# A change to a kernel

A Trainium2 kernel in raw Bass. Each change is traced through the code before it is run; then its result is given, and at the end why.

## The inputs

From the reference program:

~~~python
kernel_name = 'mk_decoder_postln_d2_seqx_r4_e1c7a7'
~~~

The reference program's inputs, by name, type and shape:

~~~text
x: float32 [8, 256, 256]
ctx_1024: float32 [8, 120, 256]
mask_BxSxS2_ik0: int32 [8, 256, 120]
L0_attn_W_Q: float32 [16, 64, 256]
L0_attn_W_K: float32 [16, 64, 256]
L0_attn_W_V: float32 [16, 64, 256]
L0_attn_W_O: float32 [16, 256, 64]
L0_xattn_W: float32 [256, 256]
L0_xattn_b: float32 [256]
L0_ffn_gate_w: float32 [256, 8]
L0_ffn_dense_1_w: float32 [8, 1024, 256]
L0_ffn_dense_1_b: float32 [8, 1024]
L0_ffn_dense_2_w: float32 [8, 256, 512]
L0_ffn_dense_2_b: float32 [8, 256]
L1_attn_Wq: float32 [256, 256]
L1_attn_Wk: float32 [256, 256]
L1_attn_Wv: float32 [256, 256]
L1_attn_gate_w: float32 [256, 256]
L1_attn_gate_b: float32 [256]
L1_attn_p_w: float32 [256, 256]
L1_attn_p_b: float32 [256]
L1_attn_out_w: float32 [256, 256]
L1_attn_out_b: float32 [256]
L1_attn_clock_w: float32 [256, 16]
L1_attn_clock_b: float32 [16]
L1_attn_ln1_g: float32 [256]
L1_attn_ln1_b: float32 [256]
L1_attn_ln2_g: float32 [256]
L1_attn_ln2_b: float32 [256]
L1_attn_mlp_w1: float32 [256, 1024]
L1_attn_mlp_b1: float32 [1024]
L1_attn_mlp_w2: float32 [1024, 256]
L1_attn_mlp_b2: float32 [256]
L1_xattn_Wq: float32 [256, 256]
L1_xattn_Wk: float32 [256, 256]
L1_xattn_Wv: float32 [256, 256]
L1_xattn_Wp: float32 [256, 256]
L1_xattn_bp: float32 [256]
L1_ffn_W_r: float32 [256, 256]
L1_ffn_W_k: float32 [256, 256]
L1_ffn_W_v: float32 [256, 256]
L1_ffn_mu_r: float32 [256]
L1_ffn_mu_k: float32 [256]
~~~

## The kernel

This version passes the check below. Parts that the changes do not touch are left out, as marked.

~~~python
import concourse.bass as bass
from concourse import mybir
from contextlib import ExitStack
import numpy as np
F32 = mybir.dt.float32
I32 = mybir.dt.int32
U32 = mybir.dt.uint32
ALU = mybir.AluOpType
ACT = mybir.ActivationFunctionType
AX = mybir.AxisListType
B, S, D = 8, 256, 256
S2 = 120
P = 128
KD = D // P
GB = 2
G = B // GB
GT = GB * S
NT = GT // P
TILES = B * S // P
# ... lines 20 to 23 left out
NE, FF = 8, 512
# ... lines 25 to 27 left out
SLOT_TILES = 2 * B * S // P + NE - 1
# ... lines 29 to 34 left out
class Memory:
# ... lines 36 to 44 left out
    def sem(self, name):
        s = self.free.pop() if self.free else self.ctx.enter_context(self.nc.semaphore(name))
        self.used.append(s)
        return s
# ... lines 49 to 60 left out
class Norm:
    def __init__(self, mem, name, y=None, product=True, turned=True):
        self.stats = mem.sem(f"{name}_stats")
        self.rstd = mem.sem(f"{name}_rstd")
        self.normed = mem.sem(f"{name}_normed")
        if product:
            self.product = mem.sem(f"{name}_product")
            self.added = mem.sem(f"{name}_added")
        if turned:
            self.turned = mem.sem(f"{name}_turned")
            self.copied = mem.sem(f"{name}_copied")
# ... lines 72 to 98 left out
        if t >= 2:
            pe.wait_ge(n.copied, NT * g + t - 1)
        for k in range(KD):
            last = pe.transpose(banks[t % 2][:, k * P:(k + 1) * P], rows(t)[:, k * P:(k + 1) * P], ident)
        last.then_inc(n.turned, 1)
def norm_copy(act, g, n, banks, out):
    for t in range(NT):
        act.wait_ge(n.turned, NT * g + t + 1)
        act.activation(out(t), banks[t % 2][:, 0:D].rearrange("p (k n) -> p k n", k=KD),
                       ACT.Copy).then_inc(n.copied, 1)
def load_expert(sp, dram, keep, e):
    w1, w2, b1, b2 = keep["experts"]
    done = keep["expload"][e % EARLY]
    sp.dma_start(w1[:, e * W1:(e + 1) * W1].rearrange("p (k n) -> p k n", k=KD),
                 dram["w1"].rearrange("e (k p) n -> e p k n", p=P)[e]).then_inc(done, 16)
    sp.dma_start(w2[:, e * W2:(e + 1) * W2].rearrange("p (k n) -> p k n", k=FC),
                 dram["w2"].rearrange("e (k p) n -> e p k n", p=P)[e]).then_inc(done, 16)
    sp.dma_start(b2[:, e * D:(e + 1) * D], dram["b2"][e:e + 1, :].to_broadcast([P, D])).then_inc(done, 16)
def attention_layers(nc, dram, memory, keep):
    with ExitStack() as ctx:
        sb = memory.take
        bank = memory.bank
        sem = memory.sem
        w1, w2, b1, b2 = keep["experts"]
        ident = keep["ident"]
        wq, wk, wv = (sb([P, KD, E0]) for _ in range(3))
        wo = sb([P, PAIRS0, D])
        wx = sb([P, KD, D])
        bx = sb([P, KD])
        gate_w = sb([P, KD, NE])
        minus_half, eps = sb([P, NT]), sb([P, NT])
        mask0 = sb([P, CAUSAL])
        xg, xt = sb([P, NT, D]), sb([P, KD, GT])
        qt, kt = sb([P, PAIRS0, GT]), sb([P, PAIRS0, GT])
        v = sb([P, NT, E0])
        SLOTS0 = 4
        prob = sb([P, SLOTS0, 2, CAUSAL])
        mx, negmax, rowsum, inv = (sb([P, SLOTS0, 2, 2]) for _ in range(4))
        memory.mark = max(memory.mark, keep["behind"])
        OH = 2 * NT
        turning = sb([P, 2 * OH * P])
        probt = cut(turning, 0, (2, 2, CAUSAL))
        ohlow, ohhigh = cut(turning, 0, (OH, P)), cut(turning, OH * P, (OH, P))
        zt = sb([P, PAIRS0, GT])
        x1, x1t = sb([P, NT, D]), sb([P, KD, GT])
        mem, memt = sb([S2, GB, D]), sb([P, KD, GB, S2])
        maski, maskf = sb([P, NT, S2], I32), sb([P, NT, S2])
        qx = sb([P, KD, GT])
        probx, probxt = sb([P, NT, S2]), sb([S2, NT, P])
        mxx, negx, sumx, invx = (sb([P, NT]) for _ in range(4))
        x2t = sb([P, KD, GT])
        score8, top8 = sb([P, NT, NE]), sb([P, NT, 8])
        at8 = sb([P, NT, 8], U32)
        gd, ge, gq = (sb([P, NT]) for _ in range(3))
        lane, earlier, ones = sb([P, P]), sb([P, P]), sb([P, P])
        token, expert, number = sb([P, TILES]), sb([P, NT, NE]), sb([P, SLOT_TILES])
        both, running = sb([P, NT, NE]), sb([P, TILES + 1, NE])
        picked, high = sb([P, 2, NT, NE]), sb([P, 2, NT])
        code, low = sb([P, 2, TILES]), sb([P, 2, TILES])
        length, end, spare = sb([P, NE]), sb([P, NE]), sb([P, NE])
        passed = sb([P, SLOT_TILES, NE - 1])
        owner, column = sb([P, SLOT_TILES]), sb([P, SLOT_TILES])
        index, table = sb([P, 1]), sb([P, P])
        ROUND = 1.5 * 2 ** 23
        REGION = B * S // P
        qweights, kweights, vweights = (sem(f"a_{n}weights") for n in "qkv")
        weights, xloaded, loaded, const, rowsout = (sem(f"a_{n}") for n in ("weights", "xloaded", "loaded", "const", "rowsout"))
        chunk, ev_act, ev_dve = sem("chunk"), sem("ev_act"), sem("ev_dve")
        scores, shifted, exped, probs = sem("scores"), sem("shifted"), sem("exped"), sem("probs")
        tposed, tcopied, heads, zcopied = sem("tposed"), sem("tcopied"), sem("heads"), sem("zcopied")
        xmm, qxr, masked, inverted = sem("xmm"), sem("qxr"), sem("masked"), sem("inverted")
        xlogit, xshift, xexp, xtp, xtc = (sem(n) for n in ("xlogit", "xshift", "xexp", "xtp", "xtc"))
        gmm, gread, gdiff, gexp = sem("gmm"), sem("gread"), sem("gdiff"), sem("gexp")
        tables, chosen, counted, ranked = sem("tables"), sem("chosen"), sem("counted"), sem("ranked")
        hotlow, hothigh, placed, gathered, selected, sourced = (sem(n) for n in ("hotlow", "hothigh", "placed", "tabled", "selected", "sourced"))
        n1, n2 = Norm(memory, "n1"), Norm(memory, "n2")
        UNITS = GB * PAIRS0
        SCORES = ((0, 1), (6, 7))
        turned = memory.psum[:, 1024:2048].rearrange("p (b n) -> p b n", b=2)[:, :, 0:CAUSAL]
        QK = 2 * PAIRS0
        VC = NT * (E0 // 512)
        NCH = QK + VC
        HALF = NCH // 2
        LOADS = 3 + GB
        TURN1, QUERIES, LOGITS, TURNX, SUMS, TURN2, GATE = 3, 5, 7, 10, 12, 15, 17
        CHOOSE, COUNT, RANK = 19, 21, 23
        block = ctx.enter_context(nc.Block())
        def tok(t):
            return slice(t * P, (t + 1) * P)
        def x2(g, t):
            return keep["x"][:, NT * g + t, :]
        @block.sync
        def _(sp):
            def load_x(g):
                sp.dma_start(xt[:, :, :], dram["xt"].rearrange("(k p) n -> p k n", p=P)[:, :, bass.ts(g, GT)]).then_inc(xloaded, 16)
            def load_rest(g):
                sp.dma_start(xg[:, :, :], dram["x"].rearrange("(g t p) n -> g p t n", p=P, t=NT)[g]).then_inc(loaded, 16)
                sp.dma_start(maski[:, :, :], dram["mask"].rearrange("(g t p) n -> g p t n", p=P, t=NT)[g]).then_inc(loaded, 16)
                sp.dma_start(mem[:, :, :], dram["ctx"].rearrange("(g b) s n -> g s b n", b=GB)[g]).then_inc(loaded, 16)
                for b in range(GB):
                    sp.dma_start(memt[:, :, b, :], dram["ctxt"].rearrange("(g b) (k p) s -> g b p k s", b=GB, p=P)[g, b]).then_inc(loaded, 16)
            load_x(0)
            for dst, src, done in ((wq, dram["wq0"], qweights), (wk, dram["wk0"], kweights), (wv, dram["wv0"], vweights),
                                   (wo, dram["wo0"], weights), (wx, dram["wx0"], weights), (gate_w, dram["gate"], weights)):
                sp.dma_start(dst[:, :, :], src.rearrange("(k p) n -> p k n", p=P)).then_inc(done, 16)
            sp.dma_start(bx[:, :], dram["bx0"]).then_inc(weights, 16)
            load_rest(0)
            for g in range(G):
                if g + 1 < G:
                    sp.wait_ge(chunk, NCH * g + NCH)
                    load_x(g + 1)
                else:
                    sp.wait_ge(zcopied, UNITS * G)
                    sp.dma_start(b1[:, :, :], dram["b1"].rearrange("p (e c) -> p e c", e=NE)).then_inc(keep["b1load"], 16)
                    for e in range(EARLY):
                        load_expert(sp, dram, keep, e)
                for t in range(NT):
                    sp.wait_ge(n2.normed, NT * g + t + 1)
                    sp.dma_start(dram["x2"].rearrange("(i p) n -> i p n", p=P)[NT * g + t], x2(g, t)).then_inc(rowsout, 16)
                if g + 1 < G:
                    sp.wait_ge(n1.added, NT * g + NT)
                    sp.wait_ge(masked, g + 1)
                    sp.wait_ge(xlogit, NT * g + NT)
                    sp.wait_ge(n2.product, NT * g + NT)
                    load_rest(g + 1)
            sp.wait_ge(rowsout, 16 * NT * G)
        @block.gpsimd
        def _(pool):
            pool.memset(ident[:, :], 0.0)
            pool.memset(mask0[:, :], 0.0)
            pool.memset(minus_half[:, :], -0.5)
            pool.memset(eps[:, :], EPS)
            pool.drain()
            pool.affine_select(out=ident[:, :], in_=ident[:, :], compare_op=ALU.not_equal, fill=1.0, base=0,
                               pattern=[[-1, P]], channel_multiplier=1)
            for c in (0, S):
                pool.affine_select(out=mask0[:, c:c + P], in_=mask0[:, c:c + P], compare_op=ALU.is_ge,
                                   fill=-1e10, base=0, pattern=[[-1, P]], channel_multiplier=1)
            pool.drain()
            pool.nop().then_inc(const, 1)
            pool.memset(earlier[:, :], 1.0)
            pool.memset(ones[:, :], 1.0)
            for v, pattern, step in ((lane, [[1, P]], 0), (number, [[1, SLOT_TILES]], 0), (token, [[P, TILES]], 1), (index, [[1, 1]], 1)):
                pool.iota(v[:, :], pattern=pattern, base=0, channel_multiplier=step, allow_small_or_imprecise_dtypes=True)
            pool.iota(expert[:, :, :], pattern=[[0, NT], [1, NE]], base=0, channel_multiplier=0,
                      allow_small_or_imprecise_dtypes=True)
            pool.drain()
            pool.affine_select(out=earlier[:, :], in_=earlier[:, :], compare_op=ALU.is_ge, fill=0.0, base=-1,
                               pattern=[[1, P]], channel_multiplier=-1)
            pool.drain()
            pool.nop().then_inc(tables, 1)
            def one_hot(n, both_parts=True):
                r, t = n % 2, n // 2
                if n >= OH:
                    pool.wait_ge(placed, n - OH + 1)
                pool.tensor_scalar(ohlow[:, n % OH, :], lane[:, :], low[:, r, t:t + 1], None, ALU.is_equal).then_inc(hotlow, 1)
                if both_parts:
                    pool.tensor_scalar(ohhigh[:, n % OH, :], lane[:, :], code[:, r, t:t + 1], token[:, t:t + 1],
                                       ALU.is_equal, ALU.mult).then_inc(hothigh, 1)
            for g in range(G):
# ... lines 259 to 265 left out
                if g == G - 1:
                    pool.wait_ge(ranked, G - 1)
                    pool.wait_ge(heads, UNITS * G)
                    for n in range(OH):
                        one_hot(n)
                norm_rstd(pool, g, n1, eps[:, :], minus_half[:, :])
                if g == G - 1:
                    for n in range(OH, 2 * OH):
                        one_hot(n)
                norm_rstd(pool, g, n2, eps[:, :], minus_half[:, :])
            for n in range(2 * OH, 3 * OH):
                one_hot(n)
            pool.wait_ge(ranked, G)
            for n in range(3 * OH, 4 * OH):
                one_hot(n, both_parts=False)
        @block.tensor
        def _(pe):
# ... lines 283 to 310 left out
                if j >= 1:
                    pe.wait_ge(tcopied, UNITS * g + j)
                for n in range(2):
                    for k, c in enumerate((0, P, S)):
                        last = pe.transpose(bank[2 + n][:, k * P:(k + 1) * P],
                                            prob[:, j % SLOTS0, n, c:c + P], ident[:, :])
                last.then_inc(tposed, 1)
            def unit_heads(g, j):
                b, m = j // PAIRS0, j % PAIRS0
                pe.wait_ge(tcopied, UNITS * g + j + 1)
                if j >= 2:
                    pe.wait_ge(zcopied, UNITS * g + j - 1)
                for k, queries, probs_of in ((0, slice(0, S), slice(0, S)), (1, slice(P, S), slice(S, S + P))):
                    for n in range(2):
                        h = 2 * m + n
                        last = pe.matmul(bank[4 + j % 2][DH0 * n:DH0 * n + DH0, queries], v[:, 2 * b + k, h * DH0:(h + 1) * DH0],
                                         probt[:, j % 2, n, probs_of], start=k == 0, stop=k == 1)
                last.then_inc(heads, 1)
            def turn(g, n, rows, banks):
                for t in range(NT):
                    pe.wait_ge(n.normed, NT * g + t + 1)
                    if t >= 2:
                        pe.wait_ge(n.copied, NT * g + t - 1)
                    for k in range(KD):
                        last = pe.transpose(bank[banks[t % 2]][:, tok(k)], rows(t)[:, tok(k)], ident[:, :])
                    last.then_inc(n.turned, 1)
            def tail_queries(g):
                pe.wait_ge(n1.copied, NT * g + NT)
                for c in range(KD):
                    for k in range(KD):
                        last = pe.matmul(bank[4 + c][:, :], wx[:, k, tok(c)], x1t[:, k, :], start=k == 0, stop=k == KD - 1)
                    last.then_inc(xmm, 1)
            def tail_logits(g):
                pe.wait_ge(qxr, KD * g + KD)
                pe.wait_ge(loaded, 16 * LOADS * (g + 1))
                for t in range(NT):
                    if t >= 2:
                        pe.wait_ge(xshift, NT * g + t - 1)
                    for k in range(KD):
                        last = pe.matmul(bank[6 + t % 2][:, 0:S2], qx[:, k, tok(t)], memt[:, k, t // 2, :],
                                         start=k == 0, stop=k == KD - 1)
                    last.then_inc(xlogit, 1)
            def tail_turn(g):
                for t in range(NT):
                    pe.wait_ge(xexp, NT * g + t + 1)
                    if t >= 2:
                        pe.wait_ge(xtc, NT * g + t - 1)
                    pe.transpose(bank[2 + t % 2][0:S2, 0:P], probx[:, t, :], ident[:, :]).then_inc(xtp, 1)
            def tail_sums(g):
                for t in range(NT):
                    pe.wait_ge(xtc, NT * g + t + 1)
                    if t >= 2:
                        pe.wait_ge(n2.added, NT * g + t - 1)
                    pe.matmul(bank[4 + t % 2][:, 0:D], probxt[:, t, :], mem[:, t // 2, :],
                              start=True, stop=True).then_inc(n2.product, 1)
            def tail_gate(g):
                pe.wait_ge(xtc, NT * g + NT)
                for t in range(NT):
                    pe.wait_ge(n2.copied, NT * g + t + 1)
                    for k in range(KD):
                        last = pe.matmul(bank[2][:, t * NE:(t + 1) * NE], x2t[:, k, tok(t)], gate_w[:, k, :],
                                         start=k == 0, stop=k == KD - 1)
                last.then_inc(gmm, 1)
            def count(g):
                pe.wait_ge(chosen, g + 1)
                if g == 0:
                    pe.wait_ge(tables, 1)
                pe.wait_ge(xtc, NT * g + NT)
                pe.matmul(bank[3][:, 0:NT * NE], earlier[:, :], both[:, :, :].rearrange("p t e -> p (t e)"), start=True, stop=False)
                last = pe.matmul(bank[3][:, 0:NT * NE], ones[:, :], running[:, NT * g:NT * (g + 1), :].rearrange("p t e -> p (t e)"),
                                 start=False, stop=True)
# ... lines 382 to 389 stand in the diff
                              start=n == 0, stop=n == 4 * OH - 1).then_inc(placed, 1)
            pe.wait_ge(const, 1)
            for c in range(NCH):
                project(0, c)
            for g in range(G):
                pe.wait_ge(ev_act, HALF * (g + 1))
                pe.wait_ge(ev_dve, HALF * (g + 1))
                if g >= 1:
                    pe.wait_ge(n2.copied, NT * g)
                    pe.wait_ge(n2.added, NT * g)
                    pe.wait_ge(gread, g)
                    pe.wait_ge(ranked, g)
                for i in range(UNITS + 4):
                    if i < UNITS:
                        unit_scores(g, i)
                    if 3 <= i < UNITS + 3:
                        unit_turn(g, i - 3)
                    if i >= 4:
                        unit_heads(g, i - 4)
                pe.wait_ge(zcopied, UNITS * g + UNITS)
                if g == 0:
                    pe.wait_ge(weights, 4 * 16)
                for t in range(NT):
                    if t >= 2:
                        pe.wait_ge(n1.added, NT * g + t - 1)
                    for m in range(PAIRS0):
                        last = pe.matmul(bank[6 + t % 2][:, 0:D], zt[:, m, tok(t)], wo[:, m, :],
                                         start=m == 0, stop=m == PAIRS0 - 1)
                    last.then_inc(n1.product, 1)
                if g == G - 1:
                    place(0)
                for c in range(NCH + 1):
                    if c == TURN1:
                        turn(g, n1, lambda t: x1[:, t, :], (2, 3))
                    if c == QUERIES:
                        tail_queries(g)
                    if c == LOGITS:
                        pe.wait_ge(n1.added, NT * g + NT)
                        tail_logits(g)
                    if c == TURNX:
                        tail_turn(g)
                    if c == SUMS:
                        tail_sums(g)
                    if c == TURN2:
                        if g == G - 1:
                            place(OH)
                        pe.wait_ge(xshift, NT * g + NT)
                        turn(g, n2, lambda t: x2(g, t), (6, 7))
# ... lines 438 to 446 stand in the diff
            pe.wait_ge(gathered, 1)
            pe.wait_ge(selected, 1)
            pe.matmul(bank[1][:, 0:SLOT_TILES], table[:, :], passed[:, :, 0], start=True, stop=True).then_inc(sourced, 1)
        def target(c):
            if c < QK:
                return (qt if c < PAIRS0 else kt)[:, c % PAIRS0, :]
            c -= QK
            return v[:, c // 2, (c % 2) * 512:(c % 2 + 1) * 512]
        @block.scalar
        def _(act):
            def leave(g, c):
                act.wait_ge(chunk, NCH * g + c + 1)
                act.activation(target(c), bank[c % 2][:, :], ACT.Copy).then_inc(ev_act, 1)
            def rows_copy(g, n, banks, out):
                for t in range(NT):
                    act.wait_ge(n.turned, NT * g + t + 1)
                    act.activation(out[:, :, tok(t)], bank[banks[t % 2]][:, 0:D].rearrange("p (k n) -> p k n", k=KD),
                                   ACT.Copy).then_inc(n.copied, 1)
            for c in range(0, NCH, 2):
                leave(0, c)
            for g in range(G):
                for i in range(UNITS + 5):
                    if i < UNITS:
                        act.wait_ge(shifted, UNITS * g + i + 1)
                        for n in range(2):
                            for t in range(2):
                                c = slice(t * P, t * P + P * (t + 1))
                                last = act.activation(prob[:, i % SLOTS0, n, c], prob[:, i % SLOTS0, n, c], ACT.Exp,
                                                      bias=negmax[:, i % SLOTS0, n, t:t + 1], scale=DH0 ** -0.5,
                                                      accum_out=rowsum[:, i % SLOTS0, n, t:t + 1])
                        last.then_inc(exped, 1)
                    j = i - 5
                    if 0 <= j < UNITS:
                        b, m = j // PAIRS0, j % PAIRS0
                        act.wait_ge(heads, UNITS * g + j + 1)
                        act.activation(zt[:, m, b * S:(b + 1) * S], bank[4 + j % 2][:, 0:S], ACT.Copy).then_inc(zcopied, 1)
                if g == 0:
                    act.wait_ge(weights, 4 * 16)
                for c in range(NCH + 1):
                    if c == TURN1:
                        rows_copy(g, n1, (2, 3), x1t)
                    if c == QUERIES:
                        act.wait_ge(xmm, KD * g + 1)
                        act.activation(qx[:, 0, :], bank[4][:, :], ACT.Identity, bias=bx[:, 0:1]).then_inc(qxr, 1)
                    if c == LOGITS:
                        for t in range(NT):
                            act.wait_ge(xshift, NT * g + t + 1)
                            act.activation(probx[:, t, :], probx[:, t, :], ACT.Exp, bias=negx[:, t:t + 1],
                                           accum_out=sumx[:, t:t + 1]).then_inc(xexp, 1)
                    if c == TURNX:
                        for t in range(NT):
                            act.wait_ge(xtp, NT * g + t + 1)
                            act.activation(probxt[:, t, :], bank[2 + t % 2][0:S2, 0:P], ACT.Copy).then_inc(xtc, 1)
                    if c == TURN2:
                        rows_copy(g, n2, (6, 7), x2t)
                    if c == GATE:
                        act.wait_ge(gdiff, g + 1)
                        act.activation(ge[:, :], gd[:, :], ACT.Exp).then_inc(gexp, 1)
                    if c < NCH and c % 2 == 0 and g + 1 < G:
                        leave(g + 1, c)
        @block.vector
        def _(dve):
            def leave(g, c):
                dve.wait_ge(chunk, NCH * g + c + 1)
                dve.tensor_copy(target(c), bank[c % 2][:, :]).then_inc(ev_dve, 1)
            def choose(g):
                tiles = slice(NT * g, NT * (g + 1))
                if g == 0:
                    dve.wait_ge(tables, 1)
                    dve.memset(running[:, 0, :], 0.0)
                dve.drain()
                for r in range(2):
                    dve.tensor_tensor(keep["chosen"][:, r, tiles, :], expert[:, :, :],
                                      keep["at"][:, tiles, r:r + 1].to_broadcast([P, NT, NE]), ALU.is_equal)
# ... lines 521 to 526 left out
            def rank(g):
# ... lines 528 to 533 left out
                place, at = keep["rank"][:, :, tiles], keep["at"][:, tiles, :].rearrange("p t r -> p r t")
                dve.tensor_reduce(place, picked[:, :, :, :], AX.X, ALU.add)
                dve.drain()
                dve.tensor_scalar(high[:, :, :], place, -(P - 1) / 2, 1 / P, ALU.add, ALU.mult)
# ... lines 538 to 542 left out
                dve.scalar_tensor_tensor(low[:, :, tiles], high[:, :, :], -float(P), place, ALU.mult, ALU.add)
# ... lines 544 to 546 left out
            def columns():
# ... lines 548 to 557 left out
                dve.tensor_tensor(passed[:, :, :], number[:, :].unsqueeze(2).to_broadcast([P, SLOT_TILES, NE - 1]),
# ... lines 559 to 567 left out
                dve.tensor_tensor(column[:, :], column[:, :], number[:, :], ALU.add)
                dve.drain()
                dve.tensor_scalar(passed[:, :, 0], column[:, :], index[:, 0:1], None, ALU.is_equal).then_inc(selected, 1)
# ... lines 571 to 573 left out
            for g in range(G):
# ... lines 575 to 584 left out
                                dve.tensor_tensor_reduce(out=prob[:, i % SLOTS0, n, c], in0=bank[SCORES[i % 2][n]][:, c], in1=mask0[:, c],
                                                         scale=1.0, scalar=-3e38, op0=ALU.add, op1=ALU.max,
                                                         accum_out=mx[:, i % SLOTS0, n, t:t + 1])
                        dve.drain()
                        dve.tensor_scalar(negmax[:, i % SLOTS0, :, :], mx[:, i % SLOTS0, :, :], -DH0 ** -0.5, None,
                                          ALU.mult).then_inc(shifted, 1)
                    j = i - 1
                    if 0 <= j < UNITS:
                        dve.wait_ge(exped, UNITS * g + j + 1)
                        dve.reciprocal(inv[:, j % SLOTS0, :, :], rowsum[:, j % SLOTS0, :, :]).then_inc(inverted, 1)
                    j = i - 3
                    if 0 <= j < UNITS:
                        dve.wait_ge(tposed, UNITS * g + j + 1)
                        if j >= 2:
                            dve.wait_ge(heads, UNITS * g + j - 1)
                        dve.tensor_copy(probt[:, j % 2, :, :], turned).then_inc(tcopied, 1)
                for t in range(NT):
                    dve.wait_ge(n1.product, NT * g + t + 1)
                    dve.tensor_tensor(n1.y[:, t, :], bank[6 + t % 2][:, 0:D], xg[:, t, :], ALU.add).then_inc(n1.added, 1)
                    norm_tile_stats(dve, g, n1, t)
                for c in range(NCH + 1):
                    if c == TURN1 - 2:
                        norm_rows(dve, g, n1, lambda t: x1[:, t, :])
                    if c == QUERIES:
                        if g == 0:
                            dve.wait_ge(weights, 4 * 16)
                        dve.wait_ge(xmm, KD * g + KD)
                        dve.tensor_scalar(qx[:, 1, :], bank[5][:, :], bx[:, 1:2], None, ALU.add).then_inc(qxr, 1)
                    if c == LOGITS:
                        for t in range(NT):
                            dve.drain()
                            dve.wait_ge(xlogit, NT * g + t + 1)
                            dve.tensor_tensor_reduce(out=probx[:, t, :], in0=bank[6 + t % 2][:, 0:S2], in1=maskf[:, t, :],
                                                     scale=1.0, scalar=-3e38, op0=ALU.add, op1=ALU.max, accum_out=mxx[:, t:t + 1])
                            dve.drain()
                            dve.tensor_scalar(negx[:, t:t + 1], mxx[:, t:t + 1], -1.0, None, ALU.mult).then_inc(xshift, 1)
                    if c == SUMS:
                        dve.wait_ge(xexp, NT * g + NT)
                        dve.reciprocal(invx[:, :], sumx[:, :])
                        dve.drain()
                        for t in range(NT):
                            dve.wait_ge(n2.product, NT * g + t + 1)
                            dve.scalar_tensor_tensor(n2.y[:, t, :], bank[4 + t % 2][:, 0:D], invx[:, t:t + 1], x1[:, t, :],
                                                     ALU.mult, ALU.add).then_inc(n2.added, 1)
                            norm_tile_stats(dve, g, n2, t)
                        norm_rows(dve, g, n2, lambda t: x2(g, t))
                    if c == GATE:
                        dve.wait_ge(gmm, g + 1)
                        dve.tensor_copy(score8[:, :, :], bank[2][:, 0:NT * NE].rearrange("p (t e) -> p t e", t=NT)).then_inc(gread, 1)
                        dve.drain()
                        for t in range(NT):
                            dve.max(top8[:, t, :], score8[:, t, :])
                        dve.drain()
                        for t in range(NT):
                            dve.max_index(at8[:, t, :], top8[:, t, :], score8[:, t, :])
                        dve.tensor_tensor(gd[:, :], top8[:, :, 1], top8[:, :, 0], ALU.subtract).then_inc(gdiff, 1)
                        dve.drain()
                        dve.tensor_copy(keep["at"][:, NT * g:NT * (g + 1), :], at8[:, :, 0:2])
                    if c == CHOOSE:
                        choose(g)
                        first, second = (keep["weight"][:, NT * g:NT * (g + 1), r] for r in range(2))
                        dve.wait_ge(gexp, g + 1)
                        dve.tensor_scalar(gq[:, :], ge[:, :], 1.0, None, ALU.add)
                        dve.drain()
                        dve.reciprocal(first, gq[:, :])
                        dve.drain()
                        dve.tensor_tensor(second, first, ge[:, :], ALU.mult)
                    if c == RANK:
                        rank(g)
                    if c < NCH and c % 2 and g + 1 < G:
                        leave(g + 1, c)
            for n in range(3 * OH, 4 * OH):
                r, t = n % 2, n // 2
                dve.wait_ge(placed, n - OH + 1)
                dve.tensor_scalar(ohhigh[:, n % OH, :], lane[:, :], code[:, r, t:t + 1], token[:, t:t + 1],
                                  ALU.is_equal, ALU.mult).then_inc(hothigh, 1)
            columns()
            dve.wait_ge(placed, 4 * OH)
            dve.tensor_copy(table[:, :], bank[0][:, 0:P]).then_inc(gathered, 1)
            dve.wait_ge(sourced, 1)
            dve.tensor_copy(keep["source"][:, :], bank[1][:, 0:SLOT_TILES])
def expert_layer(nc, dram, memory, keep):
    with ExitStack() as ctx:
        sb = memory.take
        bank = memory.bank
        sem = memory.sem
        alone = memory.alone
        w1, w2, b1, b2 = keep["experts"]
        bias = b1[:, :, :].rearrange("p e c -> p (e c)")
        ident, chosen, rank, base, owneri, source = (keep[n] for n in ("ident", "chosen", "rank", "base", "owner", "source"))
        first = sb([P, 2, TILES])
        ARRIVING = 20
        rows, rowst = sb([P, 2, D]), sb([P, 2, KD, P])
        gate, value, sig = (sb([P, FF]) for _ in range(3))
        hidden, wfix = sb([P, 2, FF]), sb([P, 2, W1])
        y = sb([P, 2, D])
        expload, b1load, ready = keep["expload"], keep["b1load"], sem("e_ready")
        rturned, rcopied = sem("rturned"), sem("rcopied")
        gathered, ystored = ([sem(f"{n}{s}") for s in range(2)] for n in ("gathered", "ystored"))
        upgate, upvalue, clipped, gated, mixed, hready = (sem(n) for n in ("upgate", "upvalue", "clipped", "gated", "mixed", "hready"))
        down, yread, wcopied = (sem(n) for n in ("down", "yread", "wcopied"))
        BANKG, BANKV, BANKY, BANKR = (0, 1), (2, 3), (4, 5), (6, 7)
        block = ctx.enter_context(nc.Block())
        @block.sync
        def _(sp):
# ... lines 690 to 695 stand in the diff
        def _(pool):
            def gather(j):
                pool.indirect_dma_start(rows[:, j % 2, :], None, dram["x2"][:, :],
                                        bass.IndirectOffsetOnAxis(ap=source[:, j:j + 1], axis=0)).then_inc(gathered[j % 2], 16)
            gather(0)
            gather(1)
# ... lines 702 to 712 stand in the diff
        def _(pe):
            def turn_rows(j):
                pe.wait_ge(gathered[j % 2], 16 * (j // 2) + 16)
                for k in range(KD):
                    last = pe.transpose(bank[BANKR[j % 2]][:, k * P:(k + 1) * P], rows[:, j % 2, k * P:(k + 1) * P], ident[:, :])
                last.then_inc(rturned, 1)
            def owner_of(j):
                return pe.value_load(owneri[0:1, j:j + 1], min_val=0, max_val=NE - 1)
            def up(j, half):
                if half == 0:
                    pe.wait_ge(rcopied, j + 1)
                    pe.wait_ge(wcopied, j + 1)
                for c in range(FC):
                    for k in range(KD):
                        last = pe.matmul(bank[(BANKG, BANKV)[half][j % 2]][:, c * P:(c + 1) * P],
                                         wfix[:, j % 2, k * 2 * FF + half * FF + c * P:k * 2 * FF + half * FF + (c + 1) * P], rowst[:, j % 2, k, :],
                                         start=k == 0, stop=k == KD - 1)
                last.then_inc((upgate, upvalue)[half], 1)
            def down_product(j, e):
                pe.wait_ge(hready, j + 1)
                if j >= 2:
                    pe.wait_ge(yread, j - 1)
                for k in range(FC):
                    last = pe.matmul(bank[BANKY[j % 2]][:, 0:D], hidden[:, j % 2, k * P:(k + 1) * P], w2[:, bass.ds(e * W2 + k * D, D)],
                                     start=k == 0, stop=k == FC - 1)
                last.then_inc(down, 1)
            turn_rows(0)
            up(0, 0)
            up(0, 1)
            turn_rows(1)
            e = owner_of(0)
            for j in range(SLOT_TILES):
                if j + 1 < SLOT_TILES:
                    up(j + 1, 0)
                    up(j + 1, 1)
                if j + 2 < SLOT_TILES:
                    turn_rows(j + 2)
                down_product(j, e)
                if j + 1 < SLOT_TILES:
                    e = owner_of(j + 1)
        @block.scalar
        def _(act):
            def copy_rows(j):
                act.wait_ge(rturned, j + 1)
                act.activation(rowst[:, j % 2, :, :], bank[BANKR[j % 2]][:, 0:D].rearrange("p (k n) -> p k n", k=KD), ACT.Copy).then_inc(rcopied, 1)
            def sigmoid(j):
                act.wait_ge(clipped, j + 1)
                act.activation(sig[:, :], gate[:, :], ACT.Sigmoid, scale=1.702).then_inc(gated, 1)
            def copy_weights(j):
                e = act.value_load(owneri[0:1, j:j + 1], min_val=0, max_val=NE - 1)
                if j < ARRIVING:
                    act.wait_ge(ready, e + 1)
                    act.sem_inc(alone, 1)
                elif j == ARRIVING:
                    act.wait_ge(ready, NE)
                if j >= 2:
                    act.wait_ge(upvalue, j - 1)
                act.activation(wfix[:, j % 2, :], w1[:, bass.ds(e * W1, W1)], ACT.Copy).then_inc(wcopied, 1)
            copy_weights(0)
            copy_rows(0)
            sigmoid(0)
            copy_weights(1)
            copy_rows(1)
            for j in range(SLOT_TILES):
                if j + 2 < SLOT_TILES:
                    copy_weights(j + 2)
                if j + 1 < SLOT_TILES:
                    sigmoid(j + 1)
                if j + 2 < SLOT_TILES:
                    copy_rows(j + 2)
                act.wait_ge(yread, j + 1)
                act.dma_start(dram["y2"].rearrange("(j p) n -> p j n", p=P)[:, j, :], y[:, j % 2, :]).then_inc(ystored[j % 2], 16)
        @block.vector
        def _(dve):
# ... lines 787 to 791 left out
            dve.tensor_reduce(first[:, :, :], chosen[:, :, :, :], AX.X, ALU.add)
            dve.drain()
            dve.scalar_tensor_tensor(rank[:, :, :], first[:, :, :], float(P), rank[:, :, :], ALU.mult, ALU.add)
# ... lines 795 to 798 left out
            def step(j, e):
# ... lines 800 to 802 left out
                for c in range(FC):
                    last = dve.tensor_scalar(gate[:, c * P:(c + 1) * P], bank[BANKG[s]][:, c * P:(c + 1) * P],
# ... lines 805 to 811 left out
                dve.wait_ge(mixed, j + 1)
                dve.scalar_tensor_tensor(hidden[:, s, :], value[:, :], -8.0, sig[:, :], ALU.max, ALU.mult).then_inc(hready, 1)
# ... lines 814 to 826 left out
def last_layers(nc, dram, memory, keep):
    with ExitStack() as ctx:
# ... lines 829 to 831 left out
        sem = memory.sem
# ... lines 833 to 879 left out
        early, weights, rows, loaded, const, stored = (sem(f"l_{n}") for n in ("early", "weights", "rows", "loaded", "const", "stored"))
        backed = [sem(f"backed{n}") for n in range(2 * NT)]
        fmm, fmread, qkmm, sqd, vmm, vcop = (sem(n) for n in ("fmm", "fmread", "qkmm", "sqd", "vmm", "vcop"))
        lgate, clr, gcr, ginv, uready, clogged, pmaxed, pexp, sumr, lsum, qsum, qfr, kfr = (sem(n) for n in (
            "lgate", "clr", "gcr", "ginv", "uready", "clogged", "pmaxed", "pexp", "sumr", "lsum", "qsum", "qfr", "kfr"))
        ssready, rnr, turning, swung, roped = (sem(n) for n in ("ssready", "rnr", "turning", "swung", "roped"))
        qktp, qkt, s1, s1m, s1e, av1, utc, ttp, ogr, ogtp, ogc = (sem(n) for n in (
            "qktp", "qkt", "s1", "s1m", "s1e", "av1", "utc", "ttp", "ogr", "ogtp", "ogc"))
        biased0, biased1, biased2, m1mm, m1g = (sem(n) for n in ("biased0", "biased1", "biased2", "m1mm", "m1g"))
        xq, xqr, xkm, xkr, xvm, xvr, xs, xshift, xe, xp, xtp, xtc, xav, xz = (sem("l_" + n) for n in (
            "xq", "xqr", "xkm", "xkr", "xvm", "xvr", "xs", "xshift", "xe", "xp", "xtp", "xtc", "xav", "xz"))
        apart, mixed, kmm, relu, kact, rmm, rsig = (sem("l_" + n) for n in ("apart", "mixed", "kmm", "relu", "kact", "rmm", "rsig"))
# ... lines 892 to 896 left out
        PERIODS = G + 2
# ... lines 898 to 906 left out
        def stages(p):
            front = p if p < G else None
            middle = p - 1 if 0 <= p - 1 < G else None
            rear = p - 2 if 0 <= p - 2 < G else None
            return front, middle, rear
        @block.sync
        def _(sp):
            def load(done, pairs):
                for dst, src in pairs:
                    sp.dma_start(dst[:, :, :], dram[src].rearrange("(k p) n -> p k n", p=P)).then_inc(done, 16)
            sp.dma_start(bm1[:, :], dram["bm1"]).then_inc(rows, 16)
            sp.dma_start(cols[:, :, :], dram["cols"]).then_inc(rows, 16)
            sp.dma_start(rope[:, :, :], dram["rope"]).then_inc(rows, 16)
            sp.dma_start(parity[:, :], dram["parity"]).then_inc(rows, 16)
            sp.dma_start(brow[:, :, :], dram["rows"].rearrange("(o r) n -> o r n", o=1).to_broadcast([P, 3, D])).then_inc(rows, 16)
            load(early, ((wgate, "wgate"), (wclock, "wclock"), (wpp, "wpp"), (wqk, "wqk"), (wv1, "wv1")))
            sp.wait_ge(n3.stats, 1)
            load(weights, ((wout, "wout"), (wm1, "wm1"), (wm2, "wm2"), (wxq, "wxq"), (wxk, "wxk"), (wxv, "wxv"), (wxp, "wxp"),
                           (wr, "wr"), (wk2, "wk2"), (wv2, "wv2")))
            def store(g):
                for t in range(NT):
                    sp.wait_ge(n8.normed, NT * g + t + 1)
                    sp.dma_start(dram["out"].rearrange("(i p) n -> i p n", p=P)[NT * g + t], x(g, t)).then_inc(stored, 16)
            for p in range(PERIODS):
# ... lines 931 to 933 left out
                if a is not None:
                    if a >= 1:
                        sp.wait_ge(xvm, GB * a)
                    for b in range(GB):
                        sp.dma_start(memt[:, :, b * S2:(b + 1) * S2], dram["ctxt"].rearrange("(g b) (k p) s -> g b p k s", b=GB, p=P)[a, b]).then_inc(loaded, 16)
            store(G - 1)
            sp.wait_ge(stored, 16 * NT * G)
        @block.gpsimd
        def _(pool):
# ... lines 943 to 987 left out
            for p in range(PERIODS):
# ... lines 989 to 1009 left out
                if a is not None and a + 1 < G:
                    pool.wait_ge(vmm, NT * a + NT)
                    gather(a + 1)
                if a is not None:
# ... lines 1014 to 1016 left out
                    if a + 1 < G:
# ... lines 1018 to 1025 left out
        def _(pe):
# ... lines 1027 to 1060 left out
            def scores(g, units):
                q = units[0] // 2
                b, m, odd = q // 4, q % 4 // 2, q % 2
                first = units[0] - 1 if len(units) == 1 else units[0]
                if first >= 1:
                    pe.wait_ge(s1e, PAIRS1 * g + first)
# ... lines 1067 to 1117 left out
            def down(g, first, last):
                for i in range(first, last):
# ... lines 1120 to 1146 left out
            for p in range(PERIODS):
# ... lines 1148 to 1247 left out
                if z is not None:
                    pe.wait_ge(mixed, 2 * z + 1)
                    for c in range(KD):
                        product(bank[6 + c][:, :], [(wk2[:, k, tok(c)], xk[:, k, :]) for k in range(KD)]).then_inc(kmm, 1)
                    pe.wait_ge(mixed, 2 * z + 2)
# ... lines 1253 to 1290 left out
                else:
# ... lines 1292 to 1307 left out
                    if a + 1 < G:
# ... lines 1309 to 1311 left out
        def _(act):
# ... lines 1313 to 1391 left out
            for p in range(PERIODS):
# ... lines 1393 to 1484 left out
                if z is not None:
                    act.wait_ge(mixed, 2 * z + 2)
# ... lines 1487 to 1509 left out
                if a is not None:
                    if a + 1 < G:
# ... lines 1512 to 1514 left out
                for b in range(2):
                    if a is not None and a + 1 < G:
# ... lines 1517 to 1520 left out
        def _(dve):
# ... lines 1522 to 1551 left out
            def mix(g, mu, dst):
# ... lines 1553 to 1558 left out
                last.then_inc(mixed, 1)
            def sums(dst, first, second, op0):
                for m in range(KD):
                    for b in range(GB):
                        part = slice(b * S, (b + 1) * S)
                        last = dve.tensor_tensor_scan(dst[:, m, part], ones[:, :] if first is None else first[:, m, part],
# ... lines 1565 to 1631 left out
            for p in range(PERIODS):
# ... lines 1633 to 1733 left out
                else:
                    for q in range(QUADS1):
# ... lines 1736 to 1746 left out
                        if a + 1 < G:
# ... lines 1748 to 1761 left out
            for b in range(2):
                normalise(G - 1, n8, lambda t: x(G - 1, t), b)
def decoder(nc, dram):
    with ExitStack() as ctx:
# ... lines 1766 to 1774 left out
        first = memory.mark
        keep["experts"] = (memory.take([P, NE * W1]), memory.take([P, NE * W2]), memory.take([P, NE, 2 * FC]), memory.take([P, NE * D]))
        keep["behind"] = memory.mark
        keep["expload"] = [memory.sem(f"expload{n}") for n in range(EARLY)]
        keep["b1load"] = memory.sem("b1load")
        memory.mark = first
# ... lines 1781 to 1788 left out
def laid_out(a):
# ... lines 1790 to 1802 left out
    return {
# ... lines 1804 to 1807 left out
        "wx0": t(a["L0_xattn_W"]), "bx0": columns(a["L0_xattn_b"]), "gate": a["L0_ffn_gate_w"],
# ... lines 1809 to 1839 left out
~~~

## The check

Each version is built for the chip and then run in the instruction-level simulator with its race detector on. The run must end, and the outputs must be finite and agree with the reference within bounds. A version can fail by a data race, a semaphore race, a deadlock, NaN or inf, wrong values, a read of memory that it has not written, or a refusal by the build. The simulator fills memory that was never written with NaN and refuses most reads of bytes that still belong to an earlier tile.

## Change 1, to the kernel above

~~~diff
--- before.py
+++ after.py
@@ -382,8 +382,8 @@
                 if g == G - 1:
                     last = pe.matmul(bank[3][:, NT * NE:NT * NE + NE], ones[:, :], running[:, TILES, :], start=True, stop=True)
                 last.then_inc(counted, 1)
-            def place(first):
-                for n in range(first, first + OH):
+            def place(first, number=OH):
+                for n in range(first, first + number):
                     pe.wait_ge(hotlow, n + 1)
                     pe.wait_ge(hothigh, n + 1)
                     pe.matmul(bank[0][:, 0:P], ohhigh[:, n % OH, :], ohlow[:, n % OH, :],
@@ -438,9 +438,11 @@
                     if c == GATE:
                         tail_gate(g)
                         if g == G - 1:
-                            place(2 * OH)
+                            place(2 * OH, OH // 2)
                     if c == COUNT:
                         count(g)
+                        if g == G - 1:
+                            place(2 * OH + OH // 2, OH // 2)
                     if c < NCH and g + 1 < G:
                         project(g + 1, c)
             place(3 * OH)
@@ -690,6 +692,8 @@
             for e in range(NE):
                 sp.wait_ge(expload[e % EARLY], 48 * (e // EARLY + 1))
                 sp.sem_inc(ready, 1)
+                if e == 0:
+                    sp.wait_ge(rturned, 2)
                 if e + EARLY < NE:
                     load_expert(sp, dram, keep, e + EARLY)
         @block.gpsimd
@@ -702,11 +706,11 @@
             for done in keep["cleared"]:
                 pool.sem_clear(done)
             for j in range(SLOT_TILES):
-                pool.wait_ge(gated, j + 1)
-                pool.tensor_tensor(sig[:, :], gate[:, :], sig[:, :], ALU.mult).then_inc(mixed, 1)
                 if j + 2 < SLOT_TILES:
                     pool.wait_ge(rturned, j + 1)
                     gather(j + 2)
+                pool.wait_ge(gated, j + 1)
+                pool.tensor_tensor(sig[:, :], gate[:, :], sig[:, :], ALU.mult).then_inc(mixed, 1)
             for s in range(2):
                 pool.wait_ge(ystored[s], 16 * ((SLOT_TILES + 1 - s) // 2))
         @block.tensor
~~~

### Trace

1. The diff in order.
 - `place(first, number=OH)`: loop length becomes a parameter; touches `hotlow`, `hothigh`, `placed`, bank 0, `ohlow`, `ohhigh`.
 - GATE and COUNT: `place(2 * OH)` becomes four matmuls after `tail_gate` and four after `count`; banks 0, 2, 3.
 - Expert layer, sync: at `e == 0`, `sp.wait_ge(rturned, 2)` after the first `ready` increment and before `load_expert`.
 - Expert layer, gpsimd: `gather(j + 2)` with its `rturned` wait moves ahead of the `gated` wait and the multiply; touches `rows`, `gathered`, `sig`, `gate`, `mixed`.

2. Coverage of n. GT = 512, NT = 4, OH = 8, TILES = 16. The calls give 0..7, 8..15, `place(16, 4)` = 16..19, `place(20, 4)` = 20..23, then 24..31. Each n occurs once and in order, so `start=n == 0` and `stop=n == 31` still bracket the group. The parameter `number` hides the SBUF tensor `number` only inside `place`, whose body uses it only in `range`. `columns()` is another scope and still sees the tensor.

3. Can the split block the one-hots? Pool makes n = 16..23 after `norm_rstd` of n2, waiting `placed` 9..16, which `place(OH)` supplies before TURN2's transposes. It then runs `pool.wait_ge(ranked, G)`. `ranked` G needs `counted`, which `count` increments with no dependence on 20..23. Pool at n = 24 waits `placed` 17, covered at GATE; n = 31 waits 24, covered at COUNT. Vector at n = 24 waits 17 and at n = 31 waits 24 likewise. For n = 20..23 the token tile is at most 11, in group 2, and `pool.wait_ge(ranked, G - 1)` covers `code` and `low`. No cycle appears.

4. Does `count` now hit a bank with an open group? It writes bank 3, while placement accumulates in bank 0. The Trainium skill's PSUM page limits a first-matmul clear to its own bank and quadrants, so bank 0's bits survive. Projection into banks 0 and 1 is absent for g = G-1 because of `g + 1 < G`. Bank 3's earlier reader is ordered by `pe.wait_ge(xtc, NT * g + NT)` inside `count`. Tensor now enters `count` sooner, but its operands are guarded by `chosen` and `tables`.

5. Does the new sync wait close a loop? `rturned` = 2 needs `turn_rows(0)`, `up(0, 0)`, `up(0, 1)`, `turn_rows(1)`. The transposes need `gathered[0]` and `gathered[1]` at 16, from the two gathers before Pool's loop. `up(0, 0)` needs `rcopied` 1 and `wcopied` 1. `copy_weights(0)` waits `ready` for owner(0) + 1. `ready` is 1 before sync blocks, enough when slot 0 belongs to expert 0. That fails only if expert 0 receives no token; 2048 tokens make 4096 choices over 8 experts, about 512 each, so it is very unlikely. The owner computation itself is left out.

6. Does anything needed for `rturned` 2 want another expert? `copy_weights(1)` may wait for a later expert, but on ScalarE it stands after `copy_rows(0)` and `sigmoid(0)`. `turn_rows(1)` needs none of its results. Sync then passes, and e = 1.. proceed with no further extra wait. `load_expert` is merely later; `expload` thresholds `48 * (e // EARLY + 1)` keep the same increments.

7. Gather overwrite. Trip 0: Pool waits `rturned` 1, then gather(2) writes slot 0, whose only printed reader, `turn_rows(0)`, has completed. Trip 1: `rturned` 2, slot 1. Trip 20: `rturned` 21, gather(22) into slot 0 after `turn_rows(20)`. SLOT_TILES = 39, so j = 36 issues gather(38), and 37 and 38 issue none. Could the increment satisfy an older `gathered` wait? Tensor has passed wait j before `rturned` j+1 exists, so each semaphore has one DMA in flight.

8. Could the moved `rturned` wait starve the multiply? Multiply j now needs `rturned` j+1. For j = 2 that is `turn_rows(2)`, issued in tensor trip 0 before `down_product(0)`. It needs gather(2), from Pool trip 0, and `up(1, ...)`, needing `rcopied` 2 and `wcopied` 2, both before ScalarE's loop. For j = 20, `turn_rows(20)` precedes `down_product(18)` and needs gather(20) from Pool trip 18, plus copies from ScalarE trip 17, which need `yread` only through 17. All are earlier work. The last trips need `rturned` at most 39 only through j + 2 < 39, so 37.

9. Did the old order protect `sig` or `gate`? Multiply j is published by `mixed`; Vector waits `mixed` j+1 before forming `hidden`. ScalarE overwrites `sig` only after `clipped` of the next step. The full step is left out, but no printed ordering of `sig` used the gather.

10. Weighing: the riskiest new access is gather(j+2) over `rows`, closed by `pool.wait_ge(rturned, j + 1)`. The riskiest wait is sync's, closed by `sp.sem_inc(ready, 1)` standing before it, given a nonempty expert 0. A pass is forecast.

Verdict before the run: it passes the check (chance of passing: 90 in 100).

### Result

The version failed with a semaphore race.

~~~text
SemaphoreRace: DVE (I-4726) increments semaphore 142:hothigh from 24 to 25 and is not ordered after PE (I-2539)'s wait for it >= 21, which can be met by Pool (I-459) (incremented it to 21) and also by this update: on hardware the wait may pass after either.
~~~

## Trying a fix

The message says the Vector engine's increment of `hothigh` from 24 to 25, its one-hot n = 24, is unordered against Tensor's wait for 21, which is n = 20 in `place`. Pool supplies 1 to 24 and Vector 25 to 32, on one semaphore. Vector's n = 24 waits only for `placed` 17, which the matmul of n = 16 gives. Formerly `place(2 * OH)` stood whole before `count`, and `rank` most likely waits for `counted`, so Vector came after all those waits. The change puts n = 20..23 behind `count`: Vector's early increment could stand in for one of Pool's, and Tensor could read an unwritten one-hot. Vector's first increment must follow Tensor's waits up to 24; waiting for `placed` 24 before the loop does that and keeps the split. `hotlow` has only Pool as its incrementer.

~~~diff
--- before.py
+++ after.py
@@ -656,4 +656,5 @@
                     if c < NCH and c % 2 and g + 1 < G:
                         leave(g + 1, c)
+            dve.wait_ge(placed, 3 * OH)
             for n in range(3 * OH, 4 * OH):
                 r, t = n % 2, n // 2
~~~

`placed` reaches 24 only through the matmul of n = 23, after Tensor's waits on `hothigh` for 21 to 24, so every Vector increment follows them. The new wait needs only Pool's n = 16..23 and `count`, whose operands Vector has prepared before it, so no cycle forms. The remaining risk is a second fault in the expert layer's moved gather or the sync wait, which the first message could have hidden; their printed waits look closed. Chance of passing: 88 in 100.

The patched version passed the check.

The run confirms the added wait, though the patched version was not run on a chip. The patch cures the fault and keeps the split, but Vector's n = 24..27 can no longer overlap matmuls 20..23. "Vector's first increment must follow Tensor's waits up to 24" is too strong: following Pool's increments to 24 would do. In "whose operands Vector has prepared", `earlier` and `ones` are Pool's. That `rank` waits for `counted` was guessed.

## Why change 1 failed

For a wait for at least a count, an increment that it did not count is safe when it is ordered after the wait or after the increments that the wait counted. The message shows an increment ordered after neither.

The likely wait on `counted` in `rank` protected these lines before the change, since `counted` came behind every wait up to `place(2 * OH)`'s last.

On a chip. By the code a chip could be harmed too. If Pool has finished `ohlow` for n = 20 but not `ohhigh`, Vector's increment can lift `hothigh` in Pool's place, and PE reads the slot 4 contents left from n = 12. That needs a late Pool and was not run. In the simulated schedule Pool had already made all its increments.

The trace in hindsight. Step 3 went wrong. It took up the split, found `placed` 17 "covered at GATE" and 24 "covered at COUNT", and ended with "No cycle appears". It tested for deadlock and for the readiness of `code` and `low`, but did not ask which engine's increments can meet each `hothigh` wait. Step 10 then named sync's wait the riskiest, passed over this one and forecast a pass, which the run refuted.

Both incrementers were printed: Pool's `ALU.is_equal, ALU.mult).then_inc(hothigh, 1)` in `one_hot`, and the same ending in Vector's closing loop. Setting Vector's entry condition, `n - OH + 1`, beside PE's waits after `count(g)` shows that `placed` gives no order: for n = 24..27 it asks only for 17..20, all supplied at GATE. The patched version asks for `3 * OH` first.

Step 4 came close with "Tensor now enters `count` sooner". It checked the operands of `count` but not what `counted` had likely been ordering for Vector.

In step 5, "about 512 each" is right as an average; that the choices spread evenly enough for expert 0 to receive a token is an assumption, since no printed input shows it. The counts in steps 2, 7 and 8 hold.

To carry over. When waits are moved past an instruction whose semaphore releases another engine, list every engine that increments the semaphore they wait on. Check that the second engine's first increment is still ordered after each moved wait, or after the increments which that wait counts, and not only that no cycle forms.
